# A change to a kernel

A Trainium2 kernel in raw Bass. Each change is traced through the code before it is run; then its result is given, and at the end why.

## The inputs

From the reference program:

~~~python
kernel_name = 'mk_seq_preln_d1_jaxref_r8_daf3a8'
~~~

The reference program's inputs, by name, type and shape:

~~~text
L0_attn_x: float32 [1, 2048, 256]
L0_attn_global_tokens: float32 [1, 16, 256]
L0_attn_ln_scale: float32 [256]
L0_attn_ln_bias: float32 [256]
L0_attn_Wq: float32 [256, 256]
L0_attn_Wk: float32 [256, 256]
L0_attn_Wv: float32 [256, 256]
L0_attn_Wo: float32 [256, 256]
L0_ffn_gate_w: float32 [64, 256]
L0_ffn_w_gate: float32 [64, 176, 256]
L0_ffn_w_up: float32 [64, 176, 256]
L0_ffn_w_down: float32 [64, 256, 176]
L0_ffn_sh_gate: float32 [352, 256]
L0_ffn_sh_up: float32 [352, 256]
L0_ffn_sh_down: float32 [256, 352]
~~~

## The kernel

This version passes the check below. Parts that the changes do not touch are left out, as marked.

~~~python
from contextlib import ExitStack
from itertools import groupby
import concourse.bass as bass
from concourse import mybir
F32 = mybir.dt.float32
BF16 = mybir.dt.bfloat16
I32 = mybir.dt.int32
U32 = mybir.dt.uint32
ALU = mybir.AluOpType
ACT = mybir.ActivationFunctionType
AX = mybir.AxisListType
P = 128
T, D = 2048, 256
NT = T // P
DC = D // P
# ... lines 16 to 20 left out
RG = 4
NJ = H // RG
HV = HD + 1
EX, TOPK, F, FS = 64, 6, 176, 352
CAP = 2 * ((T * TOPK + EX - 1) // EX)
MAIN = 256
TPE = CAP // P
FT = F - P
W1C = 2 * P + 64 + FT
META = D
# ... lines 31 to 37 left out
UN = 4
# ... lines 39 to 50 left out
AHEAD = 12
# ... lines 52 to 56 left out
RANKS = [r for first, end in RUNS for r in range(first, end)]
HALF = [BY_RANK[r] for r in RANKS]
KEY = 1 << 18
WSLOT = 2 * W1C + 2 * D
class Step:
    def __init__(self, off, i=None, coef=0):
        self.off, self.i, self.coef = off, i, coef
    def __add__(self, n):
        return Step(self.off + n, self.i, self.coef)
    def __sub__(self, n):
        return self + -n
    def times(self, per, n=0):
        const = per * self.off + n
        return const if self.i is None else self.i * (per * self.coef) + const
    def turn(self, per, n=0, ring=UN):
        const = per * (self.off // ring) + n
        return const if self.i is None else self.i * (per * self.coef // ring) + const
    @property
    def slot(self):
        return self.off % UN
    @property
    def odd(self):
        return self.off % 2
    def first(self, n=1):
        return self.i is None and self.off < n
def build(nc, x, glob, ln_s, ln_b, wq, wk, wv, wo, gate, w1, w2, shg, shu, shd, out):
    rows = nc.dram_tensor("expert_rows", (EX * CAP, ROW), F32, kind="Internal").ap()
    acc_b = nc.dram_tensor("acc_b", (T, D), F32, kind="Internal").ap()
    with ExitStack() as ctx:
        def sb(name, shape, dt=F32):
            return ctx.enter_context(nc.sbuf_tensor(name, shape, dt))
        def sem(name):
            return ctx.enter_context(nc.semaphore(name))
        def sem2(name, n=2):
            return [sem(f"{name}{j}") for j in range(n)]
        PS = ctx.enter_context(nc.psum_tensor("PS", [P, 8, 512], F32))
        passed = sem("passed")
        def hold(e, sm, value):
            e.wait_ge(sm, value)
            if not isinstance(value, int):
                e.sem_inc(passed, 1)
# ... lines 98 to 106 left out
        wq_s, wk_s, wv_s, wo_s = (sb(n, [P, DC, D]) for n in ("wq_s", "wk_s", "wv_s", "wo_s"))
# ... lines 108 to 110 left out
        shd_s = sb("shd_s", [P, 3, D])
        XN = sb("XN", [P, 2, D])
# ... lines 113 to 132 left out
        SMX = sb("SMX", [P, NT * D])
        SM = SMX[:, 0:2 * H * NK].rearrange("p (t h k) -> p t h k", t=2, h=H)
        XA = SMX[:, 0:NTL * D].rearrange("p (t d) -> p t d", t=NTL)
        smax = sb("smax", [P, 2, H])
        PT = sb("PT", [P, RG, NJ, P])
        rden = sb("rden", [P, H])
        AO = sb("AO", [P, 2, D])
        AOT = sb("AOT", [P, 2, DC, P])
        X1 = sb("X1", [P, NT, D])
# ... lines 142 to 153 left out
        half = sb("half", [P, TOPK // 2, EX], BF16)
# ... lines 155 to 160 left out
        slot = sb("slot", [P, UN, TOPK], I32)
# ... lines 162 to 175 left out
        most = sb("most", [1, 1])
        spill = sb("spill", [1, 1])
        crowded = sb("crowded", [1, 1], I32)
        TH = sb("TH", [P, FC, P])
        SG1 = sb("SG1", [P, FC, P])
        SH = sb("SH", [P, FC, P])
        TH2 = sb("TH2", [P, FC, 2 * P])
        SG2 = sb("SG2", [P, FC, 2 * P])
        SH2 = sb("SH2", [P, FC, 2 * P])
        W1 = sb("W1", [P, UN, DC, W1C])
        W2 = sb("W2", [P, UN, 2, D])
        XG = sb("XG", [P, UN, 2, ROW])
        XET = sb("XET", [P, 2, DC, MAIN])
        hit = sb("hit", [P, 2, TOPK])
        wsel = sb("wsel", [P, AHEAD, 2])
# ... lines 191 to 197 stand in the diff
        XB_flat = XB[:, :, :].rearrange("p t d -> p (t d)")
        VW_flat = VW[:, :, :, :, :].rearrange("p u n h v -> p (u n h v)")
        lent = [(XB_flat, k) for k in range(3)] + [(zero[:, :], 0)] + [(SMX[:, :], k) for k in range(3)] + [(VW_flat, 0)]
        def w1_home(j):
            if j < UN:
                return W1[:, j]
            flat, k = lent[j - UN]
            return flat[:, k * WSLOT:k * WSLOT + 2 * W1C].rearrange("p (c n) -> p c n", c=DC)
        def w2_home(j):
            if j < UN:
                return W2[:, j]
            flat, k = lent[j - UN]
            return flat[:, k * WSLOT + 2 * W1C:(k + 1) * WSLOT].rearrange("p (t d) -> p t d", t=2)
        W1S = [w1_home(j) for j in range(AHEAD)]
        W2S = [w2_home(j) for j in range(AHEAD)]
# ... lines 213 to 252 left out
        ew_loaded = sem2("ew_loaded", AHEAD)
        w2_doubled = sem("w2_doubled")
        idx_ready = sem("idx_ready")
        xg_loaded = sem2("xg_loaded", UN)
        dve_e = sem("dve_e")
        et_done, et_evac = sem("et_done"), sem("et_evac")
        gu_done, gt_done = sem("gu_done"), sem("gt_done")
        silu_ready, h_ready = sem("silu_ready"), sem("h_ready")
        dn_done, y_ready = sem("dn_done"), sem("y_ready")
# ... lines 262 to 265 left out
        S_ps = PS[:, 0:4, 0:NJ * NK].rearrange("p g (j k) -> p g j k", j=NJ)
        SM_v = SM[:, :, :, :].rearrange("p t (g j) k -> p t g j k", g=RG)
        PT_ps = PS[0:NK, 0:4, :].rearrange("p g (j q) -> p g j q", j=NJ)
        AOT_ps = PS[:, 4, 0:D].rearrange("p (c q) -> p c q", c=DC)
        XT_ps = PS[:, 4, D:2 * D].rearrange("p (c q) -> p c q", c=DC)
        O_ps = PS[:, 4, 0:H * HV].rearrange("p (h v) -> p h v", h=H)
        X2T_ps = PS[:, 5, 0:D].rearrange("p (c q) -> p c q", c=DC)
        gate_ps = PS[:, 5, D:D + EX]
        pos_ps = PS[:, 5, D + EX:D + 2 * EX]
        cnt_ps = PS[:, 5, D + 2 * EX:D + 3 * EX]
        order_ps = PS[:, 5, 0:EX]
        sorted_ps = PS[0:1, 5, EX:2 * EX]
        down_ps = PS[:, 6, 0:D]
        V_ps = PS[:, 6, 0:D]
        WO_ps = PS[:, 6, D:2 * D]
        last_pos_ps = PS[:, 6, 0:EX]
        u_ps = PS[:, 6, 0:FSP].rearrange("p (f t) -> p f t", f=FC)
        Q_ps = PS[:, 7, 0:D].rearrange("p (c q) -> p c q", c=DC)
        K_ps = PS[:, 7, D:2 * D].rearrange("p (c q) -> p c q", c=DC)
        g_ps = PS[:, 7, 0:FSP].rearrange("p (f t) -> p f t", f=FC)
        LB, LP, LC, LD, LE, LF = 1, 2, 3, 4, 5, 6
        def steps(step):
            for j in range(max(LP + NT + NPAIR + 1, NT + LF)):
                step(j)
# ... lines 290 to 295 left out
        def pair_halves():
            yield 0, slice(0, 2)
            yield 1, slice(2, FC)
        def pair_ps(first, h):
            n = (2 - h) * 2 * P
            return PS[:, first + h, 0:n].rearrange("p (f t) -> p f t", t=2 * P)
# ... lines 302 to 305 left out
        def in_flight(engine, step, even):
            if not even:
                for p in range(EX):
                    step(Step(p))
                return
            for p in range(AHEAD):
                step(Step(p))
            with engine.Fori(0, EX // AHEAD - 2) as i:
                for j in range(AHEAD):
                    step(Step(AHEAD + j, i, AHEAD))
            for p in range(AHEAD * (EX // AHEAD - 1), EX):
                step(Step(p))
        def rest_in_flight(engine, step):
            with engine.Fori(0, EX // AHEAD) as i:
                for j in range(AHEAD):
                    step(Step(EX + j, i, AHEAD))
            for p in range(EX + EX // AHEAD * AHEAD, 2 * EX):
                step(Step(p))
        def has(e, end):
            return e.i is not None or 0 <= e.off < end
# ... lines 326 to 329 left out
        def moved(half):
            return (half + 15) // 16 * 16
        def home(e):
            return e.off % AHEAD
        def y_home(e):
            return e.off % YS
        def y_uses(j, end=EX):
            return (end - 1 - j) // YS + 1
        def adds_before(e, nt):
            return e.turn(32, 0, YS) if nt == 2 else e.turn(16, 16 * y_uses(y_home(e)), YS)
        def sums_before(e, nt):
            return e.times(2) if nt == 2 else e.times(1, EX)
# ... lines 342 to 351 left out
        def _(sp):
# ... lines 353 to 368 left out
            def weights(e, j):
                sp.dma_start(W1S[j], w1[bass.ds(e, 1)].rearrange("e p c n -> p (e c) n")).then_inc(ew_loaded[j], 16)
                sp.dma_start(W2S[j][:, 0, :], w2[bass.ds(e, 1), 0:P].rearrange("e p n -> p (e n)")).then_inc(ew_loaded[j], 16)
                sp.dma_start(W2S[j][0:FT, 1, :], w2[bass.ds(e, 1), P:F].rearrange("e p n -> p (e n)"))\
                  .then_inc(ew_loaded[j], 16)
            slots = rows.rearrange("(e s) r -> e s r", e=EX)
            def expert_rows(e, j, first, nt, half=P):
                h = moved(half)
                sp.dma_start(XG[0:h, j, 0:nt, :],
                             slots[bass.ds(e, 1), first:first + nt * h, :].rearrange("e (p t) r -> p (e t) r", t=nt))\
                  .then_inc(xg_loaded[j], 16)
            def expert(p):
                return sp.value_load(ids[0:1, bass.ds(p, 1)], min_val=0, max_val=EX - 1)
            def step(s):
                a = s
                if live(a):
                    sp.wait_ge(v_evac, a + 1)
                    if a >= UN:
                        sp.wait_ge(pv_done, RG * (a - UN + 1))
                    v = a % UN
                    sp.dma_start(VW[WIN:WK, v, 0], VS[0:BLK, a % UN]).then_inc(vw_loaded[v], 16)
                    sp.dma_start(VW[0:WK, v, 1], VS[BLK - WIN:P, a % UN]).then_inc(vw_loaded[v], 16)
                    if a > 0:
                        sp.dma_start(VW[0:WIN, v, 0], VS[P - WIN:P, (a - 1) % UN]).then_inc(vw_loaded[v], 16)
                if s == LF + 2:
                    for j in range(UN):
                        weights(j, j)
                if s == 2 * LF:
                    for t in range(TPE):
                        sp.wait_ge(tile_zeroed[t], 16 * ZN)
                    sp.wait_ge(b_ready, 16)
            steps(step)
            sp.wait_ge(pt_done, RG * NT)
            sp.wait_ge(pv_done, RG * NT)
            sp.wait_ge(order_ready, 1)
            sp.wait_ge(routed, 1)
            for j in range(UN):
                expert_rows(j, j, 0, 2)
            for j in range(FIXED, AHEAD - 2):
                weights(expert(j), j)
            full = sp.value_load(crowded[0:1, 0:1], min_val=0, max_val=T)
            with sp.If(full < 1):
                for p in range(EX - UN):
                    sp.wait_ge(et_done, p + 1)
                    sp.wait_ge(idx_ready, p + 1)
                    n = p + UN
# ... lines 415 to 440 stand in the diff
                    e = expert(p)
                    expert_rows(e, j % UN, MAIN, 1)
                    weights(e, j % AHEAD)
                with sp.Fori(0, EX // AHEAD) as i:
                    for j in range(AHEAD):
                        rest(i * AHEAD + j, EX + j)
                for p in range(EX - EX % AHEAD, EX):
                    rest(p, EX + p)
                sp.wait_ge(order_ready, 1)
            sp.wait_ge(adds_closed, 1)
            sp.dma_start(XA[:, :, :], tokens(out, NT - NTL, NTL)).then_inc(rest_loaded, 16)
            sp.dma_start(XB[:, 0:NTL, :], tokens(acc_b, NT - NTL, NTL)).then_inc(rest_loaded, 16)
            for k in range(NTP):
                b = NT - NTL + 2 * k
# ... lines 455 to 458 left out
        def _(pe):
            def warm(n):
                for _ in range(n):
                    pe.matmul(PS[0:WK, 5, 0:P], ident[:, 0:WK], ident[:, :], start=True, stop=True)
            pe.wait_ge(ident_ready, 1)
            warm(WARM[0])
            def global_keys():
                pe.wait_ge(gkv_loaded, 16 * 3)
                for c in range(DC):
                    for d in range(DC):
                        mm = pe.matmul(PS[:, 0, c * G:(c + 1) * G], wk_s[:, d, c * P:(c + 1) * P], gT[:, d, :],
                                       start=(d == 0), stop=(d == DC - 1))
                mm.then_inc(glob_done, 1)
            def global_values():
                for d in range(DC):
                    mm = pe.matmul(PS[WK:NK, 5, 0:D], gT[:, d, :], wv_s[:, d, :], start=(d == 0), stop=(d == DC - 1),
# ... lines 475 to 490 left out
            def step(s):
                a, b1, b2, c, d1, d2, e1, e2 = (s - k for k in (0, LB, LP, LC, LD, LE, LE, LF))
                if live(b1):
# ... lines 494 to 500 left out
                    for half in range(2):
                        for k in range(DC):
                            for w in range(NB):
                                for g in (2 * half, 2 * half + 1):
                                    r = slice(32 * g, 32 * g + 32)
# ... lines 506 to 519 left out
                if live(a):
# ... lines 521 to 535 left out
                    elif a < LP:
# ... lines 537 to 621 left out
                if live(b2):
# ... lines 623 to 628 left out
                    for n in range(RG):
                        pe.wait_ge(pt_evac, RG * b2 + n + 1)
                        for k in range(DC):
                            for e in range(2):
                                h = 8 * k + 2 * n + e
                                for q in range(NB):
                                    mm = pe.matmul(O_ps[q * BLK:(q + 1) * BLK, h, :],
                                                   PT[0:NK, n, NB * k + q, e * BLK:(e + 1) * BLK],
# ... lines 637 to 662 left out
            def pair_down(p):
# ... lines 664 to 669 left out
                for t in range(2):
                    for f in range(FC):
                        mm = pe.matmul(PS[:, ps, t * D:(t + 1) * D], hid[:, f, t * P:(t + 1) * P], shd_s[:, f, :],
                                       start=(f == 0), stop=(f == FC - 1))
                mm.then_inc(d2_done, 1)
            for s in range(NT + 1):
                step(s)
# ... lines 677 to 715 left out
            def values():
                pe.wait_ge(aot_evac, B)
                pe.wait_ge(vw_loaded[B % UN], vw_all(B))
                for n in range(RG):
                    pe.wait_ge(pt_evac, RG * B + n + 1)
                    for k in range(DC):
                        for e in range(2):
                            h = 8 * k + 2 * n + e
                            for q in range(NB):
                                mm = pe.matmul(O_ps[q * BLK:(q + 1) * BLK, h, :],
                                               PT[0:NK, n, NB * k + q, e * BLK:(e + 1) * BLK],
# ... lines 727 to 775 left out
            def experts(nt, end, half):
                def rows_t(e):
                    h = half(e)
                    pe.wait_ge(xg_loaded[e.slot], e.turn(16, 16))
                    if not e.first(2):
                        pe.wait_ge(et_evac, e.times(1, -1))
                    for t in range(nt):
                        for d in range(DC):
                            mm = pe.transpose(PS[:, e.odd, d * MAIN + t * h:d * MAIN + (t + 1) * h],
                                              XG[0:h, e.slot, t, d * P:(d + 1) * P], ident[0:h, 0:h])
                    mm.then_inc(et_done, 1)
                def hidden(e):
                    j, q, n = home(e), e.odd, nt * half(e)
                    pe.wait_ge(ew_loaded[j], e.turn(48, 48, AHEAD))
                    pe.wait_ge(et_evac, e.times(1, 1))
                    if not e.first(2):
                        pe.wait_ge(h_ready, e.times(2, -2))
                    for u in range(2):
                        for d in range(DC):
                            mm = pe.matmul(PS[:, 2 + q, u * MAIN:u * MAIN + n], W1S[j][:, d, u * P:(u + 1) * P],
                                           XET[:, q, d, 0:n], start=(d == 0), stop=(d == DC - 1))
                    mm.then_inc(gu_done, 1)
                    for d in range(DC):
# ... lines 799 to 830 stand in the diff
                rows_t(Step(0))
# ... lines 832 to 838 stand in the diff
                pair_up(NPAIR, pair_halves())
                pair_gate(NPAIR + 1)
                pair_down(NPAIR)
                pair_up(NPAIR + 1, pair_halves())
                pair_down(NPAIR + 1)
            with pe.If(full < 1):
                experts(2, EX, graded_half)
                closing()
            with pe.Else():
                experts(2, EX, even_half)
                experts(1, 2 * EX, even_half)
                pe.wait_ge(order_ready, 1)
                closing()
        @block.scalar
        def _(act):
# ... lines 854 to 868 left out
            def globals_in():
                act.wait_ge(glob_done, 1)
                gk = PS[:, 0, 0:DC * G].rearrange("p (c g) -> p c g", c=DC)
# ... lines 872 to 881 left out
            def pt_copies(b, first):
                for n in (first, first + 1):
# ... lines 884 to 886 left out
                    act.copy(PT[0:NK, n], PT_ps[:, n]).then_inc(pt_evac, 1)
# ... lines 888 to 900 left out
            def step(s):
                a, b1, b2, c, d1, d2, e1 = (s - k for k in (0, LB, LP, LC, LD, LE, LE))
                if s == LF + 1:
                    na = T // P * D // 4
# ... lines 905 to 970 left out
            for s in range(NT + 1):
                step(s)
# ... lines 973 to 1003 left out
            rows_out(B)
            router_exps(B)
            for p in range(2, NPAIR):
                pair_tanh(p)
            act.wait_ge(order_ready, 1)
            full = act.value_load(crowded[0:1, 0:1], min_val=0, max_val=T)
            def experts(nt, end, half):
                def silus(e):
                    q, n = e.odd, nt * half(e)
                    act.wait_ge(gu_done, e.times(1, 1))
                    if not e.first(2):
                        act.wait_ge(h_ready, e.times(2, -2))
                    act.activation(SL[:, q, 0, 0:n], PS[:, 2 + q, 0:n], ACT.Silu).then_inc(silu_ready, 1)
                    act.wait_ge(gt_done, e.times(1, 1))
# ... lines 1018 to 1024 stand in the diff
                    for t in range(nt):
                        act.mul(YE[0:h, y_home(e), t, :], PS[0:h, 5 + t, e.odd * D:(e.odd + 1) * D],
                                wsel[0:h, home(e), t:t + 1]).then_inc(y_ready, 1)
                def doubled(e):
# ... lines 1029 to 1047 stand in the diff
                    for h, fs in pair_halves():
                        act.wait_ge(g2_done, 2 * p + h + 1)
                        if p > NPAIR:
                            act.wait_ge(sh2_ready, 2 * (p - 1) + h + 1)
                        elif p > 0:
                            act.wait_ge(sg2_ready, 2 * (p - 1) + h + 1)
                        act.activation(TH2[:, fs, :], pair_ps(0, h), ACT.Silu).then_inc(th2_ready, 1)
            with act.If(full < 1):
                experts(2, EX, graded_half)
                closing()
            with act.Else():
                experts(2, EX, even_half)
                experts(1, 2 * EX, even_half)
                act.wait_ge(order_ready, 1)
                closing()
        @block.vector
        def _(dve):
# ... lines 1065 to 1071 left out
            class Chain:
                def __init__(self, sem, s, per, base=0):
                    self.sem, self.s, self.per, self.n, self.base = sem, s, per, 0, base
                def __call__(self, ins, held=False):
                    self.n += 1
                    ins.then_inc(self.sem, 1)
                    value = self.s.times(self.per, self.base + self.n)
                    if held:
                        hold(dve, self.sem, value)
                    else:
                        dve.wait_ge(self.sem, value)
                def end(self):
# ... lines 1084 to 1095 left out
            def global_values():
                dve.wait_ge(glob_done, 2)
                for t in range(UN):
                    for k in range(NB):
                        i = dve.tensor_copy(VW[WK:NK, t, k, :, 0:HD], PS[WK:NK, 5, 0:D].rearrange("p (h v) -> p h v", h=H))
# ... lines 1101 to 1118 left out
            def residual(c):
# ... lines 1120 to 1123 left out
                signal(dve.scalar_tensor_tensor(out=x1, in0=x1, scalar=res_scale[:, c:c + 1], in1=WO_ps,
                                                op0=ALU.mult, op1=ALU.add), x1_ready, c + 1)
# ... lines 1126 to 1130 left out
            def weights(d2):
                wts = XR[:, d2 % UN, META + TOPK:META + 2 * TOPK]
                dve.wait_ge(gexp_ready, d2 + 1)
                link(dve.scalar_tensor_tensor(out=wsum[:, :], in0=gsum[:, :], scalar=1e-20, in1=esum[:, :],
                                              op0=ALU.mult, op1=ALU.add))
                link(dve.reciprocal(winv[:, :], wsum[:, :]))
                dve.tensor_scalar(wts, etop[:, :], winv[:, 0:1], None, ALU.mult).then_inc(wts_ready, 1)
            def marks(d2, ps=pos_ps):
                dve.wait_ge(pos_done, d2 + 1)
                signal(dve.tensor_tensor(hotp[:, :, :], hot[:, d2 % 2],
                                         ps.unsqueeze(1).broadcast_to([P, TOPK, EX]), ALU.mult), pos_read, d2 + 1)
            def choice(d1):
# ... lines 1143 to 1146 left out
                dve.tensor_scalar(gmax[:, :], top[:, 0:1], -1.0, None, ALU.mult).then_inc(gmax_ready, 1)
                signal(dve.max_index(topi[:, :], top[:, :], gate_ps), topi_ready, d1 + 1)
            def slots(d2):
                link(dve.tensor_reduce(place[:, :], hotp[:, :, :], AX.X, ALU.add))
                link(dve.tensor_scalar(over[:, :], place[:, :], float(CAP - 1), float(BIG), ALU.is_gt, ALU.mult))
                link(dve.scalar_tensor_tensor(out=slotf[:, :], in0=XR[:, d2 % UN, META:META + TOPK], scalar=float(CAP),
                                              in1=place[:, :], op0=ALU.mult, op1=ALU.add))
                if d2 >= UN:
                    dve.wait_ge(slot_stored[d2 % UN], 96 * (d2 // UN))
                signal(dve.tensor_tensor(slot[:, d2 % UN, :], slotf[:, :], over[:, :], ALU.add), slot_ready, d2 + 1)
            def lists(d1):
# ... lines 1158 to 1164 left out
                link(dve.tensor_tensor(half[:, :, :], hot[:, d1 % 2, 0:n, :], hot[:, d1 % 2, n:2 * n, :], ALU.add))
                link(dve.tensor_tensor(half[:, 0, :], half[:, 0, :], half[:, 1, :], ALU.add))
                signal(dve.tensor_tensor(M[:, d1 % 2, :], half[:, 0, :], half[:, 2, :], ALU.add), m_ready, d1 + 1)
            def rows(c):
# ... lines 1169 to 1172 left out
                dve.tensor_scalar(XR[:, c % UN, 0:D], X1[:, c, :], mv3[:, 0:1], rstd3[:, 0:1],
                                  ALU.subtract, ALU.mult).then_inc(x2_ready, 1)
            def attended(b2):
# ... lines 1176 to 1179 left out
                dve.tensor_tensor(AO[:, b2 % 2, :].rearrange("p (h v) -> p h v", h=H), O_ps[:, :, 0:HD],
                                  rden[:, :].unsqueeze(2).broadcast_to([P, H, HD]), ALU.mult).then_inc(ao_ready, 1)
            def step(s):
                b1, b2, c, d1, d2, e1, e2 = (s - k for k in (LB, LP, LC, LD, LE, LE, LF))
                if live(b1):
# ... lines 1185 to 1189 left out
                    for g in range(RG):
# ... lines 1191 to 1197 left out
                        dve.scalar_tensor_tensor(out=sm, in0=sp_, scalar=SM_SCALE,
                                                 in1=mk,
                                                 op0=ALU.mult, op1=ALU.add).then_inc(s_read, 1)
# ... lines 1201 to 1204 left out
                if live(b1):
                    for k in range(2):
# ... lines 1207 to 1209 left out
                        h = slice(8 * k, 8 * k + 8)
                        dve.tensor_reduce(smax[:, b1 % 2, h], SM[:, b1 % 2, h, :], AX.X, ALU.max, negate=True)\
                           .then_inc(max_ready, 1)
                if live(b1) and b1 + 2 in BY_DVE:
# ... lines 1214 to 1216 left out
                    dve.tensor_scalar(XN[:, n % 2, :], X1[:, n, :], scale1[:, n:n + 1], shift1[:, n:n + 1],
                                      ALU.mult, ALU.add).then_inc(xn_by_dve, 1)
# ... lines 1219 to 1226 left out
                if early(e1):
# ... lines 1228 to 1230 left out
                    dve.scalar_tensor_tensor(out=SG1[:, :, :], in0=TH[:, :, :], scalar=1.0, in1=g_ps,
                                             op0=ALU.add, op1=ALU.mult).then_inc(sg_ready, 1)
                if live(c):
                    residual(c)
                if live(d2):
                    weights(d2)
# ... lines 1237 to 1245 left out
                if early(e1):
# ... lines 1247 to 1250 left out
                    dve.scalar_tensor_tensor(out=SH[:, :, :], in0=SG1[:, :, :], scalar=0.5, in1=u_ps,
                                             op0=ALU.mult, op1=ALU.mult).then_inc(sh_mul, 1)
                if live(b2):
                    attended(b2)
            def pair_add(p):
                dve.wait_ge(d2_done, p + 1)
                for t in range(2):
                    b = NL + 2 * p + t
                    dve.scalar_tensor_tensor(out=X1[:, b, :], in0=PS[:, pair_home(p)[1], t * D:(t + 1) * D],
                                             scalar=res_shift[:, b:b + 1], in1=X1[:, b, :],
                                             op0=ALU.add, op1=ALU.add).then_inc(sh_add, 1)
            def pair_product(p):
                for h, fs in pair_halves():
# ... lines 1264 to 1266 left out
                    dve.scalar_tensor_tensor(out=SG2[:, fs, :], in0=TH2[:, fs, :], scalar=1.0, in1=pair_ps(0, h),
                                             op0=ALU.add, op1=ALU.mult).then_inc(sg2_ready, 1)
            def pair_hidden(p):
                for h, fs in pair_halves():
# ... lines 1271 to 1274 left out
                    dve.scalar_tensor_tensor(out=pair_home(p)[0][:, fs, :], in0=SG2[:, fs, :], scalar=0.5, in1=pair_ps(2, h),
                                             op0=ALU.mult, op1=ALU.mult).then_inc(sh2_ready, 1)
            for s in range(NT + 1):
                step(s)
            B = NT - 1
            weights(B - 3)
# ... lines 1281 to 1287 left out
            weights(B - 2)
# ... lines 1289 to 1296 left out
            weights(B - 1)
# ... lines 1298 to 1304 left out
            weights(B)
# ... lines 1306 to 1310 left out
            def ranks():
# ... lines 1312 to 1314 left out
                link(dve.tensor_tensor(diag[:, :], cnt_ps[0:EX, :], eye, ALU.mult))
                link(dve.tensor_reduce(count_e[:, :], diag[:, :], AX.X, ALU.add))
                link(dve.scalar_tensor_tensor(out=key_row[:, :], in0=cnt_ps[0:EX, :], scalar=float(EX), in1=tie[:, :],
                                              op0=ALU.mult, op1=ALU.add))
                link(dve.tensor_tensor(diag[:, :], key_row[:, :], eye, ALU.mult))
# ... lines 1320 to 1342 left out
            def experts(nt, end, half):
                def choices(e):
                    h = moved(half(e))
                    j, k = e.slot, home(e)
                    link = Chain(dve_e, e, NE)
                    dve.wait_ge(xg_loaded[j], e.turn(16, 16))
                    if nt == 1:
                        dve.wait_ge(y_stored[y_home(e)], adds_before(e, nt))
                    elif not e.first(AHEAD):
                        dve.wait_ge(y_stored[y_home(e)], e.turn(32, -32, YS))
                    idx, wts = (XG[0:h, j, 0:nt, META + n * TOPK:META + (n + 1) * TOPK] for n in range(2))
                    token = XG[0:h, j, 0:nt, META + 2 * TOPK]
                    hh = hit[0:h, 0:nt, :]
                    which = e if nt == 2 else e - EX
                    link(dve.scalar_tensor_tensor(out=hh, in0=idx, scalar=by_rank[0:h, bass.ds(which.times(1), 1)], in1=wts,
                                                  op0=ALU.is_equal, op1=ALU.mult))
                    link(dve.tensor_reduce(wsel[0:h, k, 0:nt], hh, AX.X, ALU.add))
                    link(dve.tensor_scalar(lost[0:h, 0:nt], token, 0.0, float(BIG), ALU.is_equal, ALU.mult))
                    dve.scalar_tensor_tensor(out=dest[0:h, k, 0:nt], in0=lost[0:h, 0:nt], scalar=-1.0, in1=token,
                                             op0=ALU.add, op1=ALU.add).then_inc(idx_ready, 1)
                    link.end()
                def rows_t(e):
                    n = nt * half(e)
                    dve.wait_ge(et_done, e.times(1, 1))
                    if not e.first(2):
                        dve.wait_ge(gt_done, e.times(1, -1))
                    dve.tensor_copy(XET[:, e.odd, :, 0:n],
                                    PS[:, e.odd, :].rearrange("p (c n) -> p c n", c=DC)[:, :, 0:n]).then_inc(et_evac, 1)
# ... lines 1371 to 1396 stand in the diff
                if nt == 2:
                    pair_add(NPAIR - 2)
# ... lines 1399 to 1408 stand in the diff
                for h, fs in pair_halves():
                    dve.wait_ge(th2_ready, 2 * p + h + 1)
                    dve.wait_ge(u2_done, 2 * p + h + 1)
                    dve.tensor_tensor(hid[:, fs, :], TH2[:, fs, :], pair_ps(2, h), ALU.mult).then_inc(sh2_ready, 1)
            def closing():
                dve.wait_ge(d2_done, NPAIR)
                tail_product(NPAIR)
                tail_product(NPAIR + 1)
                dve.wait_ge(rest_loaded, 32)
                dve.wait_ge(out_filled, 16 * 3)
                signal(dve.tensor_tensor(X1[:, NT - NTL:NT, :], XA[:, :, :], XB[:, 0:NTL, :], ALU.add), rest_summed, 1)
                pair_add(NPAIR)
                pair_add(NPAIR + 1)
            with dve.If(full < 1):
# ... lines 1423 to 1430 left out
        def _(pool):
# ... lines 1432 to 1443 left out
            def norms(first, n):
                r = slice(first, first + n)
                mean, var, p = mv1[:, r, 0], mv1[:, r, 1], power[:, 0:n]
                pool.wait_ge(var1_ready, first + n)
                link(pool.tensor_scalar(vt1[:, r], var, 1.0 + LN_EPS, LN_EPS * LN_EPS, ALU.mult, ALU.add))
                pool.tensor_scalar(neg1[:, r], mean, -1.0, None, ALU.mult)
                link(pool.tensor_tensor(scale1[:, r], vt1[:, r], p, ALU.pow))
                pool.tensor_tensor(shift1[:, r], neg1[:, r], scale1[:, r], ALU.mult).then_inc(norm_ready, 1)
            def residual_norms(first, n):
                r = slice(first, first + n)
# ... lines 1454 to 1456 left out
                pool.tensor_tensor(res_shift[:, r], neg1[:, r], rt1[:, r], ALU.mult)
# ... lines 1458 to 1482 left out
            def order_constants():
# ... lines 1484 to 1487 left out
                pool.tensor_scalar(tie[:, 0:FIXED], tie[:, 0:FIXED], float(KEY), None, ALU.mult)
# ... lines 1489 to 1494 left out
                for rank_0, end in RUNS:
                    n = end - rank_0
# ... lines 1497 to 1501 left out
            def step(s):
                b1, c, d1, d2 = s - LB, s - LC, s - LD, s - LE
                def root(c):
                    pool.wait_ge(var_ready, c + 1)
                    if c > 0:
                        pool.wait_ge(x2_ready, c)
                    pool.tensor_tensor(rstd3[:, :], veps[:, :], power[:, 0:1], ALU.pow).then_inc(rstd_ready, 1)
                if live(c) and c < NT - 1:
                    root(c)
                if s == LF + 3:
                    order_constants()
                if c * 2 in range(ZN):
                    for k in (2 * c, 2 * c + 1):
                        zero_piece(pool, 2, k).then_inc(tile_zeroed[2], 16)
                if live(d1):
                    if d1 >= UN:
                        pool.wait_ge(slot_stored[d1 % UN], 96 * (d1 // UN))
                    pool.tensor_copy(XR[:, d1 % UN, META + 2 * TOPK:META + 2 * TOPK + 1], token1[:, d1:d1 + 1])\
                        .then_inc(token_ready, 1)
                if live(d2):
                    pool.wait_ge(pos_done, d2 + 1)
                    pool.wait_ge(m_ready, d2 + 1)
                    if d2 > 0:
                        pool.wait_ge(macc_ready, d2)
                    pool.tensor_tensor(Macc[:, :], Macc[:, :], M[:, d2 % 2, :], ALU.add).then_inc(macc_ready, 1)
                    if d2 < TPE:
                        pool.wait_ge(tile_zeroed[d2], 16 * ZN)
                    pool.wait_ge(slot_ready, d2 + 1)
                    pool.wait_ge(wts_ready, d2 + 1)
                    pool.wait_ge(token_ready, d2 + 1)
                    if live(b1 + 1):
                        pool.wait_ge(s_done, 2 * (b1 + 2))
                    elif b1 >= NT:
                        pool.wait_ge(pv_done, RG * NT)
                    for k in range(TOPK):
                        if c == NT - 1 and k == TOPK // 2:
                            root(c)
                        pool.indirect_dma_start(rows, bass.IndirectOffsetOnAxis(ap=slot[:, d2 % UN, k:k + 1], axis=0),
                                                XR[:, d2 % UN, :], None, bounds_check=EX * CAP - 1,
                                                oob_is_err=False).then_inc(slot_stored[d2 % UN], 16)
            steps(step)
# ... lines 1543 to 1553 left out
            def added(e, target, nt, h):
                for t in range(nt):
                    hold(pool, y_ready, sums_before(e, nt) + (t + 1))
                    pool.indirect_dma_start(target, bass.IndirectOffsetOnAxis(ap=dest[0:h, home(e), t:t + 1], axis=0),
                                            YE[0:h, y_home(e), t, :], None, bounds_check=T - 1, oob_is_err=False,
                                            compute_op=ALU.add).then_inc(y_stored[y_home(e)], 16)
            def main(e, h):
                hold(pool, idx_ready, e.times(1, 1))
                if not e.first(2):
                    before = e - 2
                    hold(pool, y_stored[y_home(before)], before.turn(32, 32, YS))
                elif e.odd:
                    pool.wait_ge(out_filled, 16 * 3)
                added(e, out if e.odd else acc_b, 2, h)
# ... lines 1568 to 1571 left out
            def rest(e):
                hold(pool, idx_ready, e.times(1, 1))
                before = e - 1
                hold(pool, y_stored[y_home(before)], before.turn(16, 16 * y_uses(y_home(before)) + 16, YS))
# ... lines 1576 to 1583 left out
            def fold():
                def piece(v):
                    return v[0:(NT - NTL) * P, :].rearrange("(p n) d -> p (n d)", p=P).rearrange("p (k w) -> p k w", w=4 * D)
# ... lines 1587 to 1589 left out
            with pool.Else():
                in_flight(pool, main_even, True)
                landed(2)
                rest_in_flight(pool, rest)
# ... lines 1594 to 1598 left out
def kernel(**inputs):
# ... lines 1600 to 1606 left out
    w1 = _np.zeros((EX, D, W1C), wg.dtype)
    w1[:, :, 0:P] = wg[:, :, 0:P]
    w1[:, :, P:2 * P] = wu[:, :, 0:P]
    w1[:, :, 2 * P:2 * P + FT] = wg[:, :, P:F]
    w1[:, :, 2 * P + 64:W1C] = wu[:, :, P:F]
    data = [
        ("x", a["L0_attn_x"].reshape(T, D)), ("glob", a["L0_attn_global_tokens"].reshape(G, D).T),
# ... lines 1614 to 1626 left out
    args.append(nc.dram_tensor("out", (T, D), F32, kind="ExternalOutput").ap())
    build(nc, *args)
    r = _run(nc, [arrays], core_ids=[0])
    return r.results[0]["out"].reshape(1, T, D)
~~~

## The check

Each version is built for the chip and then run in the instruction-level simulator with its race detector on. The run must end, and the outputs must be finite and agree with the reference within bounds. A version can fail by a data race, a semaphore race, a deadlock, NaN or inf, wrong values, a read of memory that it has not written, or a refusal by the build. The simulator fills memory that was never written with NaN and refuses most reads of bytes that still belong to an earlier tile.

## Change 1, to the kernel above

~~~diff
--- before.py
+++ after.py
@@ -191,7 +191,7 @@
         lost = sb("lost", [P, 2])
         dest = sb("dest", [P, AHEAD, 2], I32)
         SL = sb("SL", [P, 2, 2, MAIN])
-        HE = sb("HE", [P, 2, 2, MAIN])
+        HE = PT[:, :, :, :].rearrange("p g j q -> p (g j q)").rearrange("p (u t n) -> p u t n", u=UN, t=2)
         YE = sb("YE", [P, YS, 2, D])
         zero = sb("zero", [P, ZW])
         XB = sb("XB", [P, NT, D])
@@ -415,26 +415,29 @@
                     expert_rows(expert(n), n % UN, 0, 2, HALF[n])
                     if p < 2:
                         weights(expert(AHEAD - 2 + p), AHEAD - 2 + p)
-                    if p + AHEAD < EX:
-                        sp.wait_ge(dn_done, p + 1)
-                        weights(expert(p + AHEAD), p % AHEAD)
+                    elif p - 2 + AHEAD < EX:
+                        sp.wait_ge(dn_done, p - 1)
+                        weights(expert(p - 2 + AHEAD), (p - 2) % AHEAD)
             with sp.Else():
-                for j in range(AHEAD - 2, AHEAD):
-                    weights(expert(j), j)
-                with sp.Fori(0, EX // AHEAD - 1) as i:
-                    for j in range(AHEAD):
-                        hold(sp, et_done, i * AHEAD + (j + 1))
-                        hold(sp, idx_ready, i * AHEAD + (j + 1))
-                        expert_rows(expert(i * AHEAD + (j + UN)), j % UN, 0, 2)
-                        hold(sp, dn_done, i * AHEAD + (j + 1))
-                        weights(expert(i * AHEAD + (j + AHEAD)), j)
-                for p in range(EX - EX % AHEAD - AHEAD, EX - UN):
+                for p in range(2):
                     sp.wait_ge(et_done, p + 1)
                     sp.wait_ge(idx_ready, p + 1)
                     expert_rows(expert(p + UN), p % UN, 0, 2)
-                    if p + AHEAD < EX:
-                        sp.wait_ge(dn_done, p + 1)
-                        weights(expert(p + AHEAD), p % AHEAD)
+                    weights(expert(AHEAD - 2 + p), AHEAD - 2 + p)
+                with sp.Fori(0, EX // AHEAD - 1) as i:
+                    for j in range(AHEAD):
+                        hold(sp, et_done, i * AHEAD + (j + 3))
+                        hold(sp, idx_ready, i * AHEAD + (j + 3))
+                        expert_rows(expert(i * AHEAD + (j + 2 + UN)), (j + 2) % UN, 0, 2)
+                        hold(sp, dn_done, i * AHEAD + (j + 1))
+                        weights(expert(i * AHEAD + (j + AHEAD)), j)
+                for p in range(EX - EX % AHEAD - AHEAD + 2, EX - UN):
+                    sp.wait_ge(et_done, p + 1)
+                    sp.wait_ge(idx_ready, p + 1)
+                    expert_rows(expert(p + UN), p % UN, 0, 2)
+                    if p - 2 + AHEAD < EX:
+                        sp.wait_ge(dn_done, p - 1)
+                        weights(expert(p - 2 + AHEAD), (p - 2) % AHEAD)
                 def rest(p, j):
                     hold(sp, idx_ready, p + (EX - UN + 1))
                     hold(sp, dn_done, p + (EX - UN + 1))
@@ -799,32 +802,52 @@
                         mm = pe.matmul(PS[0:W1C - 2 * P, TAIL[q], 0:n], W1S[j][:, d, 2 * P:W1C], XET[:, q, d, 0:n],
                                        start=(d == 0), stop=(d == DC - 1))
                     mm.then_inc(gt_done, 1)
+                def down_head(e, opens):
+                    j, h = home(e), half(e)
+                    c = slice(e.odd * D, (e.odd + 1) * D)
+                    for t in range(nt):
+                        pe.matmul(PS[0:h, 5 + t, c], HE[:, e.slot, 0, t * h:(t + 1) * h], W2S[j][:, 0, :],
+                                  start=opens, stop=False)
+                def down_tail(e, closes):
+                    j, h = home(e), half(e)
+                    c = slice(e.odd * D, (e.odd + 1) * D)
+                    for t in range(nt):
+                        r = slice(64 * t, 64 * t + FT)
+                        mm = pe.matmul(PS[0:h, 5 + t, c], HE[r, e.slot, 1, t * h:(t + 1) * h], W2S[j][r, 1, :],
+                                       start=False, stop=closes)
+                    mm.then_inc(dn_done, 1)
                 def down(e):
-                    j, q, h = home(e), e.odd, half(e)
                     pe.wait_ge(h_ready, e.times(2, 2))
-                    if nt == 2:
-                        pe.wait_ge(w2_doubled, e.times(1, 1))
+                    pe.wait_ge(y_ready, sums_before(e, nt))
+                    down_head(e, True)
+                    down_tail(e, True)
+                def down_two(e):
+                    pe.wait_ge(h_ready, e.times(2, 4))
+                    pe.wait_ge(w2_doubled, e.times(1, 2))
                     if not e.first():
                         pe.wait_ge(y_ready, sums_before(e, nt))
-                    c = slice(q * D, (q + 1) * D)
-                    for t in range(nt):
-                        pe.matmul(PS[0:h, 5 + t, c], HE[:, q, 0, t * h:(t + 1) * h], W2S[j][:, 0, :], start=True, stop=False)
-                    for t in range(nt):
-                        r = slice(64 * t, 64 * t + FT)
-                        mm = pe.matmul(PS[0:h, 5 + t, c], HE[r, q, 1, t * h:(t + 1) * h], W2S[j][r, 1, :],
-                                       start=False, stop=True)
-                    mm.then_inc(dn_done, 1)
-                def step(e):
+                    down_head(e, True)
+                    down_head(e + 1, False)
+                    down_tail(e, False)
+                    down_tail(e + 1, True)
+                def step_one(e):
                     if has(e + 1, end):
                         hidden(e + 1)
                     if has(e + 2, end):
                         rows_t(e + 2)
                     down(e)
+                def step(e):
+                    if has(e + 2, end):
+                        hidden(e + 2)
+                    if has(e + 4, end):
+                        rows_t(e + 4)
+                    if e.odd:
+                        down_two(e - 1)
                 if nt == 1:
                     rows_t(Step(EX))
                     rows_t(Step(EX + 1))
                     hidden(Step(EX))
-                    rest_in_flight(pe, step)
+                    rest_in_flight(pe, step_one)
                     return
                 pair_down(NPAIR - 2)
                 pe.wait_ge(sg2_ready, 2 * NPAIR)
@@ -832,7 +855,10 @@
                 rows_t(Step(1))
                 pair_down(NPAIR - 1)
                 hidden(Step(0))
+                rows_t(Step(2))
                 pe.wait_ge(sh_add, NT - NTL)
+                hidden(Step(1))
+                rows_t(Step(3))
                 in_flight(pe, step, half is even_half)
             def closing():
                 pair_gate(NPAIR)
@@ -1018,7 +1044,7 @@
                     act.activation(SL[0:FT, q, 1, 0:n], PS[0:FT, TAIL[q], 0:n], ACT.Silu).then_inc(silu_ready, 1)
                 def weighted(e):
                     h = half(e)
-                    act.wait_ge(dn_done, e.times(1, 1))
+                    act.wait_ge(dn_done, e.times(1, 2 - e.odd if nt == 2 else 1))
                     act.wait_ge(idx_ready, e.times(1, 1))
                     if not e.first(YS):
                         act.wait_ge(y_stored[y_home(e)], adds_before(e, nt))
@@ -1029,19 +1055,25 @@
                     j = home(e)
                     act.wait_ge(ew_loaded[j], e.turn(48, 48, AHEAD))
                     act.copy(W2S[j][64:64 + FT, 1, :], W2S[j][0:FT, 1, :]).then_inc(w2_doubled, 1)
-                def step(e):
+                def step_one(e):
                     if has(e + 1, end):
                         silus(e + 1)
                     weighted(e)
-                    if nt == 2 and has(e + 2, end):
+                def step(e):
+                    if has(e + 2, end):
+                        silus(e + 2)
                         doubled(e + 2)
+                    if e.odd:
+                        weighted(e - 1)
+                        weighted(e)
                 if nt == 1:
                     silus(Step(EX))
-                    rest_in_flight(act, step)
+                    rest_in_flight(act, step_one)
                     return
                 doubled(Step(0))
                 doubled(Step(1))
                 silus(Step(0))
+                silus(Step(1))
                 in_flight(act, step, half is even_half)
             def closing():
                 for p in range(NPAIR, NPAIR + NTP):
@@ -1371,26 +1403,29 @@
                 def product(e):
                     q, n = e.odd, nt * half(e)
                     dve.wait_ge(silu_ready, e.times(2, 1))
-                    if not e.first(2):
-                        dve.wait_ge(dn_done, e.times(1, -1))
-                    dve.tensor_tensor(HE[:, q, 0, 0:n], SL[:, q, 0, 0:n], PS[:, 2 + q, MAIN:MAIN + n], ALU.mult)\
+                    if not e.first(UN):
+                        dve.wait_ge(dn_done, e.times(1, 1 - UN))
+                    dve.tensor_tensor(HE[:, e.slot, 0, 0:n], SL[:, q, 0, 0:n], PS[:, 2 + q, MAIN:MAIN + n], ALU.mult)\
                        .then_inc(h_ready, 1)
                 def tail_products(e):
                     q, h = e.odd, half(e)
                     dve.wait_ge(silu_ready, e.times(2, 2))
                     for t in range(nt):
                         c = slice(t * h, (t + 1) * h)
-                        i = dve.tensor_tensor(HE[64 * t:64 * t + FT, q, 1, c], SL[0:FT, q, 1, c],
+                        i = dve.tensor_tensor(HE[64 * t:64 * t + FT, e.slot, 1, c], SL[0:FT, q, 1, c],
                                               PS[64:64 + FT, TAIL[q], c], ALU.mult)
                     i.then_inc(h_ready, 1)
+                lead = nt
+                def ahead(e):
+                    if has(e, end):
+                        product(e)
+                    if has(e + lead, end):
+                        rows_t(e + lead)
+                    if has(e, end):
+                        tail_products(e)
+                        choices(e)
                 def step(e):
-                    if has(e + 1, end):
-                        product(e + 1)
-                    if has(e + 2, end):
-                        rows_t(e + 2)
-                    if has(e + 1, end):
-                        tail_products(e + 1)
-                        choices(e + 1)
+                    ahead(e + nt)
                 first = Step(0 if nt == 2 else EX)
                 rows_t(first)
                 rows_t(first + 1)
@@ -1399,10 +1434,13 @@
                     pair_add(NPAIR - 1)
                 choices(first)
                 product(first)
-                tail_products(first)
                 if nt == 1:
+                    tail_products(first)
                     rest_in_flight(dve, step)
                 else:
+                    rows_t(first + 2)
+                    tail_products(first)
+                    ahead(first + 1)
                     in_flight(dve, step, half is even_half)
             def tail_product(p):
                 hid = pair_home(p)[0]
~~~

### Trace

1. The hunks in order.
- `HE` stops being its own tensor and becomes a four-slot view of `PT`.
- SP (both branches): expert weights are loaded two steps later than the rows; in the graded branch only the wait on `dn_done` is renumbered, in the other also those on `et_done` and `idx_ready`.
- PE: `down` is split into `down_head`/`down_tail`. `down_two` handles two experts in banks 5 and 6. `hidden` and `rows_t` run further ahead.
- PE prologue: adds `rows_t(2)`, `hidden(1)` and `rows_t(3)`.
- ACT: the `dn_done` value in `weighted` changes, steps become paired, and `silus(1)` moves to the prologue.
- DVE: `product` and `tail_products` index `HE` by `e.slot`, the `dn_done` wait changes, and work runs two ahead when `nt == 2`.

2. Shape of the view. The attention index `h = 8 * k + 2 * n + e` gives 16 heads, so NJ = 4 and `PT` holds 4·4·128 = 2048 words per partition. `UN`·2·`MAIN` = 4·2·256 = 2048, so the rearrangement is exact. SBUF use falls.

3. Could the first `HE` write hit `PT` while attention still uses it? PE reads `PT` in `values()`, earlier in its stream than `hidden(Step(0))`. DVE writes only after `silu_ready` 1. ACT raises that after `gu_done` 1, which sits on a matmul of `hidden(0)`. The Trainium skill's TensorE page says matmuls start and complete in program order, so the old reads are finished. ACT's `PT` copies precede them through `pt_evac`. That chain closes the alias.

4. Are all `HE` bytes written before use? The head reads all partitions over columns `t*h:(t+1)*h`, and `product` writes `0:n` with n = 2h. The tail reads rows `64*t:64*t+FT`, the rows `tail_products` writes. `down_two(0)` waits `h_ready` 4, which counts both writes for experts 0 and 1.

5. `HE` slot reuse. `product(4)` waits `dn_done` 4+1-4 = 1, `product(5)` waits 2, and `product(63)` waits 60. Each count means expert e-4 has left the slot. In the second phase, `product(64)` waits 61, so expert 60 is done. UN divides AHEAD, so `e.slot` stays right inside the loops.

6. PE order for `nt == 2` is hidden(0), rows(2), hidden(1), rows(3); step 0 does hidden(2), rows(4); step 1 does hidden(3), rows(5), down_two(0). DVE does product(0), rows(2), tail(0), product(1), rows(3), tail(1), choices(1), then ahead(2).
- PE rows(2) waits `et_evac` 1, already given by DVE rows(0).
- DVE rows(2) waits `et_done` 3 and `gt_done` 1, both issued before the `sh_add` wait on PE.
- DVE's pair additions come earlier in its stream than these, so `sh_add` is reached.
- PE hidden(2) waits `h_ready` 2 from tail(0), and hidden(3) waits 4 from tail(1).
No cycle forms. `XET` and banks 0 and 1 keep their two-slot waits, `gt_done` e-1 and `et_evac` e-1.

7. A middle trip, e = 13. PE does hidden(15) with `h_ready` 28, rows(17), then down_two(12) with `h_ready` 28, `w2_doubled` 14 and `y_ready` 24. ACT does silus(15), doubled(15), then weighted(12) and weighted(13). `y_ready` 24 was complete after ACT's step 11. In the last trip, step 63, `has` stops the look-ahead and down_two(62) waits `h_ready` 128 and `y_ready` 124.

8. Can ACT read bank 5 or 6 while PE still writes the partner's half? Even e waits `dn_done` e+2 and odd e waits e+1, so both see the pair complete. The next pair waits `y_ready` 2e, covering every earlier read. The shared-bank collision is closed.

9. Accumulation bits. `down_head(e, True)` clears bits in bank 5 or 6 over the quadrants written. `down_head(e + 1, False)` then finds clear bits in the other columns and overwrites; both tails add. The skill's PSUM page gives this as a valid idiom for disjoint columns: one start, on the first matmul only. A second start would have erased the first group's bits, and there is none. Does the start cover the partner's quadrants? That needs half(e+1) to reach no further quadrant than half(e). `even_half` appears to be constant, from the 128-row loads. For `graded_half`, each run visits ranks in rising order, plausibly with sizes falling. `RUNS` and `BY_RANK` are in left-out lines, so a pair straddling a run with a larger second half remains unproved.

10. Row tiles. The tail for t = 0 uses rows 0–47 into bank 5, and t = 1 uses rows 64–111 into bank 6. The next expert's tails repeat that mapping, so the two small row tiles never share a bank.

11. SP, graded branch. At p the rows go to p+4 after `et_done` and `idx_ready` p+1, which guard the XG slot. Weights p+10 wait `dn_done` p-1, meaning expert p-2, the last user of that home. p = 0 and 1 load 10 and 11; p = 53 loads 63. Rows(p+4) can be delayed by the previous trip's `dn_done` p-2. PE before rows(p+4) has completed at least p-1 downs, so this is no deadlock.

12. SP, other branch. The prologue gives rows 4 and 5 and weights 10 and 11. The loop with i = 0..3 gives rows 6..53 and weights 12..59, with slot `(j + 2) % UN` matching i·12+j+6. The tail p = 50..59 gives rows 54..63 and weights 60..63. Nothing is missed or doubled. `rest` for e = 64 waits `dn_done` 61, met by down_two(60).

13. `choices` runs one expert earlier. Its `y_stored` wait still guards `dest` and `wsel`: `YS` is left out, but the formula depends on the expert, not the step. Expert 12 needs only an old add, and ACT's weighted(0) comes at step 1. `doubled(e + 2)` still follows `ew_loaded`, itself after the old user's `dn_done`.

14. Second phase. `lead = 1` restores the old DVE order. `down(64)` waits `y_ready` 128, exactly 2·64. Closing on PE follows down_two(62), and its last `pair_down` depends on ACT work issued after weighted(63).

15. No printed line yields a fault. The riskiest new access is the partner head with start off in banks 5 and 6, closed by `down_head(e, True)` just before it, subject to the unseen order of halves. The forecast is that the version passes; wrong values from an odd pair of halves is the main residual risk.

Verdict before the run: it passes the check (chance of passing: 82 in 100).

### Result

The version passed the check. It also gave the right result on a Trainium2 chip.

## Why change 1 passed

A near version failed with a data race:

~~~text
PsumBankConflict: PSUM bank conflict (core 0): Activation READ(PS) and the earlier PE WRITE(PS) both use PSUM bank 5, partitions 0-31, and nothing orders them: the earlier instruction is PE instruction #1577 and engine Activation is only synchronized with PE instructions through #1576.
Prior Instruction I-6559 :  PE Matmult out=[dt.float32@PS_set+2816:[[4096, 128], [1, 256]]] in=[dt.float32@W2_set+768:[[2048, 48], [1, 256]], dt.float32@PT_set+768:[[2048, 48], [1, 128]]] start_tensor_calc=False stop_tensor_calc=True tile_size=(64, 128) tile_position=(0, 0) 
[cut]
~~~

From that version to this one:

~~~diff
--- before.py
+++ after.py
@@ -1045,5 +1045,5 @@
                 def weighted(e):
                     h = half(e)
-                    act.wait_ge(dn_done, e.times(1, 1))
+                    act.wait_ge(dn_done, e.times(1, 2 - e.odd if nt == 2 else 1))
                     act.wait_ge(idx_ready, e.times(1, 1))
                     if not e.first(YS):
~~~

The riskiest place is ACT's read of banks 5 and 6 in `weighted`. `down_two` now interleaves two experts in those banks. For the pair 0 and 1, `down_tail(e, False)` raises `dn_done` to 1, and `down_tail(e + 1, True)` then writes the same banks again in the other 256 columns.

The near version kept `act.wait_ge(dn_done, e.times(1, 1))`, so `weighted(0)` could start at 1. Its message fits exactly. PS+2816 is 5·512 + 256, the odd half of bank 5. PT+768 and W2+768 are both 512 + 256, the tail of slot 1, and the 48 rows are `FT`. So PE #1577 is expert 1's tail for t = 0. ACT was ordered only through #1576, likely expert 0's last tail, which carries the increment.

This version waits for `2 - e.odd` when `nt == 2`: expert 0 waits 2 and expert 1 waits 2. In the other direction, the next pair waits `sums_before(e, nt)` on `y_ready`.

Disjoint columns do not help. The rule, from the message and the Trainium skill's PSUM page, is that two engines must be ordered per bank and 32-partition quadrant. The old `down` had no partner's write between an increment and its read, and the next expert waited for `y_ready`.

The trace in hindsight. The forecast was right. Step 8 decided it: "Even e waits `dn_done` e+2 and odd e waits e+1" recounts correctly, and it is exactly what the near version lacked. Step 9 left the order of `graded_half` within a pair open, because `RUNS` and `BY_RANK` are left out. The pass shows no wrong values from it on the inputs run. Step 13 rested on `YS`, also left out. Step 14's account of the last `pair_down` rested partly on left-out lines. Step 15 named the start flag as the riskiest access, while the demonstrated hazard was the bank read that step 8 had closed.

To carry over. When two accumulation groups are interleaved in one PSUM bank, recount the wait of every reader on another engine: it must cover the last matmul into that bank and quadrant that does not itself wait for the reader, not the last matmul of the reader's own columns.
